# A change to a kernel

A Trainium2 kernel in raw Bass. Each change is traced through the code before it is run; then its result is given, and at the end why.

## The inputs

From the reference program:

~~~python
kernel_name = 'mk_adaln_attn_ffn_d1_seqx_r8_84e520'
~~~

The reference program's inputs, by name, type and shape:

~~~text
x: float32 [32, 32, 512]
itok_B_78_3631: int32 [32]
itok_Bx16_0_63: int32 [32, 16]
itok_B_207_1644: int32 [32]
L0_cond_log_dt: float32 [32]
L0_cond_C: float32 [32, 64, 2]
L0_cond_log_A_real: float32 [32, 64]
L0_cond_A_imag: float32 [32, 64]
L0_cond_D: float32 [32]
L0_attn_w_qkv: float32 [6144, 512]
L0_attn_w_dense: float32 [512, 4096]
L0_cond2_Wq: float32 [4096, 512]
L0_cond2_Wk: float32 [1024, 512]
L0_cond2_Wv: float32 [1024, 512]
L0_cond2_Wo: float32 [512, 4096]
L0_cond2_q_norm_w: float32 [128]
L0_cond2_k_norm_w: float32 [128]
L0_cond2_k_cache: float32 [64, 32, 8, 128]
L0_cond2_v_cache: float32 [64, 32, 8, 128]
L0_ffn_lora_A: float32 [8, 16, 512]
L0_ffn_lora_B: float32 [8, 512, 16]
L0_ffn_W: float32 [512, 512]
L0_ffn_bias: float32 [512]
L0_ffn_lora_weights: float32 [8]
~~~

## The kernel

This version passes the check below. Parts that the changes do not touch are left out, as marked.

~~~python
from contextlib import ExitStack
import numpy as np
import concourse.bass as bass
from concourse import mybir
F32 = mybir.dt.float32
F32R = mybir.dt.float32r
I32 = mybir.dt.int32
ALU = mybir.AluOpType
ACT = mybir.ActivationFunctionType
X = mybir.AxisListType.X
P = 128
B, S, E = 32, 32, 512
TOK = B * S
EC = E // P
TT = TOK // P
HALF = TOK // 2
HQ, HK, D = 32, 8, 128
G = HQ // HK
N_MODES = 64
# ... lines 20 to 25 left out
SCALE = float(D) ** -0.5
# ... lines 27 to 30 left out
TWO_PI = 2.0 * np.pi
ROUND = 1.5 * 2.0 ** 23
def split_const(v, bits, n):
    parts = []
    for _ in range(n - 1):
        e = int(np.floor(np.log2(abs(v))))
        q = 2.0 ** (e - bits + 1)
        h = float(np.round(v / q) * q)
        parts.append(h)
        v -= h
    return parts + [float(v)]
PI2 = split_const(TWO_PI, 12, 2)
LN2 = split_const(float(np.log(2.0)), 12, 2)
EXP_TERMS = [1.0 / 5040, 1.0 / 720, 1.0 / 120, 1.0 / 24, 1.0 / 6, 0.5, 1.0]
I_STEPS, J_STEPS = 16, 32
ANG = 2 * I_STEPS + J_STEPS + 2
# ... lines 47 to 55 stand in the diff
C_KEYPOS = C_CAUSAL + S
C_PART = C_KEYPOS + KEYS
C_RUNPAGE = C_PART + 1
C_RUNPOS = C_RUNPAGE + NPP
C_COLS = C_RUNPOS + 1
def constants():
    c = np.zeros((P, C_COLS), np.float32)
    p = np.arange(P)
    c[:, C_ID:C_ID + P] = np.eye(P)
    steps = np.concatenate([np.arange(I_STEPS) * J_STEPS, np.arange(I_STEPS) * J_STEPS, np.arange(J_STEPS), [1, 1]])
    c[:, C_LSTEP:C_LSTEP + ANG] = steps
# ... lines 67 to 74 stand in the diff
    c[:, C_CAUSAL:C_CAUSAL + S] = np.where(np.arange(S)[None, :] <= (p % S)[:, None], 0.0, -BIG)
    key_pos = np.full((RUN, NPP + 1, PSIZE // RUN), -BIG, np.float32)
    key_pos[:, :NPP] = np.arange(CACHE).reshape(NPP, RUN, PSIZE // RUN).transpose(1, 0, 2)
    c[:, C_KEYPOS:C_PART] = key_pos.reshape(1, KEYS)
    c[:, C_PART] = p
    per_page = PSIZE // RUN
    c[:, C_RUNPAGE:C_RUNPAGE + NPP] = np.arange(NPP)[None, :] % (P // per_page) == (p // per_page)[:, None]
    c[:, C_RUNPOS] = p % per_page
    return c
class Chain:
    def __init__(self, eng, sem):
        self.eng, self.sem, self.n = eng, sem, 0
    def __call__(self, instruction):
        self.n += 1
        instruction.then_inc(self.sem, 1)
        self.eng.wait_ge(self.sem, self.n)
def bc(ap, axis, shape):
    return ap.unsqueeze(axis).broadcast_to(shape)
def reduce_angle(step, v, ang, k, row_shift):
    step(v.scalar_tensor_tensor(out=k, in0=ang, scalar=1.0 / TWO_PI, in1=row_shift, op0=ALU.mult, op1=ALU.add))
    step(v.tensor_scalar(k, k, ROUND, ROUND, ALU.add, ALU.subtract))
    for part in PI2:
        step(v.scalar_tensor_tensor(out=ang, in0=k, scalar=-part, in1=ang, op0=ALU.mult, op1=ALU.add))
    step(v.scalar_tensor_tensor(out=ang, in0=row_shift, scalar=TWO_PI, in1=ang, op0=ALU.mult, op1=ALU.add))
    step(v.tensor_scalar(ang, ang, float(np.float32(3.1415925)), float(np.float32(-3.1415925)), ALU.min, ALU.max))
def accurate_exp(step, v, x, r, k, ki):
    step(v.tensor_scalar(x, x, -87.0, 88.0, ALU.max, ALU.min))
    step(v.tensor_scalar(k, x, 1.0 / float(np.log(2.0)), ROUND, ALU.mult, ALU.add))
    step(v.tensor_scalar(k, k, ROUND, None, ALU.subtract))
    step(v.scalar_tensor_tensor(out=r, in0=k, scalar=-LN2[0], in1=x, op0=ALU.mult, op1=ALU.add))
    step(v.scalar_tensor_tensor(out=r, in0=k, scalar=-LN2[1], in1=r, op0=ALU.mult, op1=ALU.add))
# ... lines 106 to 114 stand in the diff
        self.hi = ctx.enter_context(nc.sbuf_tensor("w_hi", [P, 2, EC, 5 * D], F32R))
        self.lo = ctx.enter_context(nc.sbuf_tensor("w_lo", [P, 2, EC, 5 * D], F32R))
HG = 8
# ... lines 118 to 124 stand in the diff
        ps = lambda name, shape: ctx.enter_context(nc.psum_tensor(name, shape, F32))
        sem = lambda name: ctx.enter_context(nc.semaphore(name))
# ... lines 127 to 133 stand in the diff
        ang = sb("ang", [P, S, NA])
        turns = sb("turns", [P, HG, NA])
        mag = sb("mag", [P, S, NA])
        coef = sb("coef", [P, S, I_STEPS])
        coef2 = sb("coef2", [P, HG, I_STEPS])
        kern = sb("kern", [I_STEPS, S, J_STEPS])
        skip_row = sb("skip_row", [1, S])
        zeros = sb("zeros", [S, P])
        u_rev = sb("u_rev", [P, 2 * EC - 1, S, B])
        toep = sb("toep", [P, TOEP, E])
        len_i = sb("len_i", [P, B], I32)
        len_f = sb("len_f", [P, B])
        keep = sb("keep", [P, EC, B])
        y = space[:, 0:NPP, :, :].rearrange("p n h s -> p (n h s)").rearrange("p (c b s) -> p c b s", c=EC, b=B)
        p_kern = ps("p_kern", [I_STEPS, GROUPS, E])
        p_conv = ps("p_conv", [P, 2, 4, EC, B])
        modes_in = sem("modes_in")
        cst_in = sem("cst_in")
        row_in = sem("row_in")
        zeros_ready = sem("zeros_ready")
        zeros_out = sem("zeros_out")
        decay_ready = sem("decay_ready")
# ... lines 156 to 165 stand in the diff
        angles_ready = sem("angles_ready")
        sines_ready = sem("sines_ready")
        coef_ready = sem("coef_ready")
        kern_done = sem("kern_done")
        kern_taken = sem("kern_taken")
        kern_ready = sem("kern_ready")
        kern_out = sem("kern_out")
        toep_in = [sem(f"toep_in{i}") for i in range(TOEP)]
        conv_done = sem("conv_done")
        y_ready = sem("y_ready")
        split_done = sem("split_done")
        v_weights_in = sem("v_weights_in")
        v_weights_hi = sem("v_weights_hi")
        v_weights_lo = sem("v_weights_lo")
        hi_ready = sem("hi_ready")
        d_re, d_im = tmp[:, 4, :], tmp[:, 5, :]
        lstep = cst[:, C_LSTEP:C_LSTEP + NA]
        group = lambda a, g: a[:, g * HG:(g + 1) * HG]
        flat = lambda a: a.rearrange("p h n -> p (h n)")
        y_flat = y[:, :, :, :].rearrange("p c b s -> p c (b s)")
        v_pieces = lambda q: [((2 * q + i) // EC, (2 * q + i) % EC) for i in range(2)]
        four_heads = lambda a, q: a.rearrange("p c (b s) -> p (c b) s", s=S)[:, :, 4 * q:4 * q + 4]
        kpad = io["kpad"]
        kp_rows = kpad.rearrange("(h m) -> h m", h=S)
        block = ctx.enter_context(nc.Block())
        @block.sync
        def _(sp):
            sp.dma_start(modes[:, :, :].rearrange("p i h -> p (i h)"), io["modes"]).then_inc(modes_in, 16)
            sp.dma_start(cst[:, :], io["cst"]).then_inc(cst_in, 16)
            sp.dma_start(skip_row[:, :], io["D"].rearrange("(o h) -> o h", o=1)).then_inc(row_in, 16)
            sp.dma_start(len_i[:, :], io["length"].partition_broadcast(P)).then_inc(row_in, 16)
            sp.dma_start(u_rev[:, EC - 1:, :, :].rearrange("p c s b -> p c (s b)"),
# ... lines 198 to 204 stand in the diff
                sp.dma_start(weights.raw[:, n, :, 0:E], w_qkv[:, :, at:at + E]).then_inc(v_weights_in, 16)
            sp.wait_ge(zeros_out, 16)
            def load(s_at, slot):
                win = kpad[bass.ds(s_at * (P + E) + 1, P + E - 1)]
# ... lines 209 to 242 stand in the diff
                tt(group(kern, g)[0:1, :, 0], group(kern, g)[0:1, :, 0], skip_row[:, g * HG:(g + 1) * HG], ALU.add).then_inc(kern_ready, 1)
        @block.scalar
# ... lines 245 to 264 stand in the diff
                nc.scalar.activation(four_heads(y_hi[:, :, :], q), four_heads(y_flat, q), ACT.Copy).then_inc(hi_ready, 1)
                if q < EC:
                    for n, c in v_pieces(q):
                        nc.scalar.activation(weights.hi[:, n, c, 0:E], weights.raw[:, n, c, 0:E], ACT.Copy).then_inc(v_weights_hi, 1)
        @block.vector
        def _(v):
            step = Chain(v, dve_step)
            v.memset(zeros[:, :], 0.0).then_inc(zeros_ready, 1)
            v.wait_ge(modes_in, 16)
# ... lines 274 to 284 stand in the diff
            reduce_angle(step, v, step_ang[:, :, :], step_turns[:, :, :],
                         bc(cst[:, C_SHIFT + NA:C_SHIFT + ANG], 2, [P, 2, S]))
            v.engine_nop().then_inc(step_angles_ready, 1)
            def angles(g):
                step(v.tensor_tensor(group(ang, g), bc(d_im[:, g * HG:(g + 1) * HG], 2, [P, HG, NA]),
                                     bc(lstep, 1, [P, HG, NA]), ALU.mult))
# ... lines 291 to 324 stand in the diff
                v.wait_ge(mag_ready, g + 1)
                step(v.tensor_tensor(ang[:, hs, :], ang[:, hs, :], mag[:, hs, :], ALU.mult))
                step(v.tensor_tensor(coef[:, hs, :], ang[:, hs, 0:I_STEPS], bc(alpha[:, hs], 2, [P, HG, I_STEPS]), ALU.mult))
                step(v.tensor_tensor(coef2[:, :, :], ang[:, hs, I_STEPS:2 * I_STEPS], bc(beta[:, hs], 2, [P, HG, I_STEPS]), ALU.mult))
                v.tensor_tensor(coef[:, hs, :], coef[:, hs, :], coef2[:, :, :], ALU.add).then_inc(coef_ready, 1)
            def mask_outputs(q):
                v.wait_ge(conv_done, 4 * q + 4)
                v.tensor_tensor(y[:, :, :, 4 * q:4 * q + 4].rearrange("p c b s -> p c s b"),
                                p_conv[:, q % 2, :, :, :].rearrange("p s c b -> p c s b"),
                                bc(keep[:, :, :], 2, [P, EC, 4, B]), ALU.mult).then_inc(y_ready, 1)
            def split_low(q):
                v.wait_ge(hi_ready, q + 1)
                v.tensor_tensor(four_heads(y_lo[:, :, :], q), four_heads(y_flat, q), four_heads(y_hi[:, :, :], q).bitcast(F32),
                                ALU.subtract).then_inc(split_done, 1)
# ... lines 339 to 342 left out
            for c in range(EC):
                step(v.tensor_scalar(keep[:, c, :], len_f[:, :], cst[:, C_LPOS + c:C_LPOS + c + 1], None, ALU.is_gt))
# ... lines 345 to 350 left out
            for q in range(1, S // 4):
                mask_outputs(q)
                split_low(q - 1)
                if q <= EC:
                    for n, c in v_pieces(q - 1):
                        v.wait_ge(v_weights_hi, n * EC + c + 1)
                        v.tensor_tensor(weights.lo[:, n, c, 0:E], weights.raw[:, n, c, 0:E],
                                        weights.hi[:, n, c, 0:E].bitcast(F32), ALU.subtract).then_inc(v_weights_lo, 1)
            split_low(S // 4 - 1)
        @block.tensor
        def _(pe):
            def kernels(g):
                pe.wait_ge(coef_ready, g + 1)
                for h in range(HG):
                    last = pe.matmul(p_kern[:, g, h * J_STEPS:(h + 1) * J_STEPS], coef[:, g * HG + h, :],
                                     ang[:, g * HG + h, 2 * I_STEPS:NA], start=True, stop=True)
# ... lines 367 to 380 left out
            for g in range(GROUPS):
                for s in range(g * HG, (g + 1) * HG):
                    convolve(s)
                    if s == KERNELS_AFTER.get(g + 2):
# ... lines 385 to 389 left out
def gqa(nc, io, cst, x_res, y_hi, y_lo, weights, tables):
    with ExitStack() as ctx:
        sb = lambda name, shape, dt=F32: ctx.enter_context(nc.sbuf_tensor(name, shape, dt))
        sem = lambda name: ctx.enter_context(nc.semaphore(name))
# ... lines 394 to 408 left out
        causal = cst[:, C_CAUSAL:C_CAUSAL + S]
# ... lines 410 to 420 left out
        x_hi_ready = sem("x_hi_ready")
        x_lo_ready = sem("x_lo_ready")
        scores_done = sem("scores_done")
        masked = sem("masked")
        top_ready = sem("top_ready")
        centred = sem("centred")
        exp_done = sem("exp_done")
        total_ready = sem("total_ready")
        inverse_ready = sem("inverse_ready")
        probs_ready = sem("probs_ready")
        unfolded = sem("unfolded")
        turned = sem("turned")
        val_done = sem("val_done")
        o_hi_ready = sem("o_hi_ready")
# ... lines 435 to 440 stand in the diff
        OT = 2 * EC
        w_qkv = io["w_qkv_t"].rearrange("(c p) n -> p c n", p=P)
        w_dense = io["w_dense_t"].rearrange("(m p) n -> p m n", p=P)
        w_next = io["w_vkq_t"].rearrange("(c p) n -> p c n", p=P)
        v_rows = io["v_attn"].rearrange("(t p) n -> p t n", p=P)
        heads = lambda body, eng: (body(0, True, False), body(1, False, False),
                                   _loop(eng, 2, HK - 1, lambda k: body(k, False, False)), body(HK - 1, False, True))
        second = lambda k: isinstance(k, int) and k == 1
        pick = lambda o, hf, j: o[:, :, :].rearrange("p g (hf bg j s) -> p hf j bg g s", hf=2, j=4, s=S)[:, hf, j]
        block = ctx.enter_context(nc.Block())
        @block.sync
        def _(sp):
            sp.dma_start(w_raw[:, :, 0:E], w_qkv[:, :, 0:E]).then_inc(w_in, 16)
            sp.dma_start(w_raw[:, :, E:5 * D], w_qkv[:, :, HQ * D:HQ * D + D]).then_inc(w_in, 16)
            sp.dma_start(wd_raw[:, :, :], w_dense[:, 0:G, :]).then_inc(wd_in, 16)
            for t in range(VT):
                sp.wait_ge(proj_taken, t + 1)
# ... lines 458 to 463 stand in the diff
                if not first:
                    sp.wait_ge(val_done, 2 * k)
                sp.dma_start(v_nat[:, :, :], v_rows[:, :, bass.ds(v_col, D)]).then_inc(v_in, 16)
                if last:
                    sp.wait_ge(w_lo_ready, EC * HK)
                    sp.dma_start(weights.raw[:, 0, :, 0:E], w_next[:, :, 0:E]).then_inc(w_next_in, 16)
                    sp.wait_ge(wd_lo_ready, G * HK)
                    sp.dma_start(weights.raw[:, 1, :, 0:E], w_next[:, :, E:2 * E]).then_inc(w_next_in, 16)
                else:
                    sp.wait_ge(w_lo_ready, EC * (k + 1))
                    sp.dma_start(w_raw[:, :, 0:E], w_qkv[:, :, bass.ds(q_col, E)]).then_inc(w_in, 16)
                    sp.dma_start(w_raw[:, :, E:5 * D], w_qkv[:, :, bass.ds(k_col, D)]).then_inc(w_in, 16)
                    sp.wait_ge(wd_lo_ready, G * (k + 1))
                    sp.dma_start(wd_raw[:, :, :], w_dense[:, bass.ds(d_row, G), :]).then_inc(wd_in, 16)
# ... lines 478 to 481 left out
        def _(act):
# ... lines 483 to 497 left out
            def exponentials(k, hf):
                act.wait_ge(centred, 2 * k + hf + 1)
                nc.scalar.activation(probs[:, hf, :, :], probs[:, hf, :, :], ACT.Exp).then_inc(exp_done, 1)
# ... lines 501 to 543 left out
            for i in range(OT):
                act.wait_ge(out_added, (HK - 1) * OT + i + 3)
                at = slice(i // EC * HALF, (i // EC + 1) * HALF)
                nc.scalar.activation(y_hi[:, i % EC, at], x_res[:, i % EC, at], ACT.Copy).then_inc(x_hi_ready, 1)
        @block.vector
        def _(v):
            flat = lambda a: a.rearrange("p a b -> p (a b)")
            def centre(k, hf):
# ... lines 552 to 555 left out
                v.scalar_tensor_tensor(out=probs[:, hf, :, :], in0=probs[:, hf, :, :], scalar=SCALE,
                                       in1=bc(causal, 1, [P, B // 2, S]), op0=ALU.mult, op1=ALU.add).then_inc(masked, 1)
# ... lines 558 to 560 left out
                v.tensor_tensor(probs[:, hf, :, :], probs[:, hf, :, :], bc(top[:, hf, :], 2, [P, B // 2, S]),
                                ALU.subtract).then_inc(centred, 1)
            def normalise(k, hf, first):
                n = 2 * k + hf + 1
                v.wait_ge(exp_done, n)
                v.tensor_reduce(total[:, hf, :], probs[:, hf, :, :], X, ALU.add).then_inc(total_ready, 1)
                v.wait_ge(total_ready, n)
                v.reciprocal(total[:, hf, :], total[:, hf, :]).then_inc(inverse_ready, 1)
                v.wait_ge(inverse_ready, n)
                v.tensor_tensor(probs[:, hf, :, :], probs[:, hf, :, :], bc(total[:, hf, :], 2, [P, B // 2, S]),
# ... lines 571 to 575 left out
            def add_out(k, i):
                v.wait_ge(out_done, k * OT + i + 1)
                at = x_res[:, i % EC, i // EC * HALF:(i // EC + 1) * HALF]
                v.tensor_tensor(at, at, p_proj[:, i % 2, :], ALU.add).then_inc(out_added, 1)
            def split_values(k, hf):
                for j in range(4):
                    v.wait_ge(o_hi_ready, 8 * k + 4 * hf + j + 1)
                    v.tensor_tensor(pick(o_lo, hf, j), p_val[:, j, :, :].rearrange("p bg (g s) -> p bg g s", s=S),
                                    pick(o_hi, hf, j).bitcast(F32), ALU.subtract).then_inc(o_lo_ready, 1)
            def split_w(k, c):
# ... lines 586 to 588 left out
                v.tensor_tensor(w_lo[:, c, cols], w_raw[:, c, cols], w_hi[:, c, cols].bitcast(F32), ALU.subtract).then_inc(w_lo_ready, 1)
            def split_wd(k):
                for c in range(G):
                    v.wait_ge(wd_hi_ready, G * k + c + 1)
                    v.tensor_tensor(wd_lo[:, c, :], wd_raw[:, c, :], wd_hi[:, c, :].bitcast(F32), ALU.subtract).then_inc(wd_lo_ready, 1)
            def body(k, first, last):
# ... lines 595 to 604 left out
                add = lambda i: add_out(k - 1, i)
# ... lines 606 to 608 left out
                add(0)
                centre(k, 1)
                add(1)
                split_w(k + 1, 0)
                add(2)
                normalise(k, 1, first)
                add(3)
                split_values(k, 0)
                add(4)
                split_w(k + 1, 1)
                split_w(k + 1, 2)
                add(5)
                split_w(k + 1, 3)
                add(6)
                add(7)
                if last:
                    split_wd(k)
                split_values(k, 1)
# ... lines 627 to 632 stand in the diff
                at = slice(i // EC * HALF, (i // EC + 1) * HALF)
                v.tensor_tensor(y_lo[:, i % EC, at], x_res[:, i % EC, at], y_hi[:, i % EC, at].bitcast(F32), ALU.subtract).then_inc(x_lo_ready, 1)
            for i in range(OT):
                add_out(HK - 1, i)
                if i >= 1:
                    split_x(i - 1)
            split_x(OT - 1)
        @block.tensor
        def _(pe):
            for t in range(VT):
                if t >= 2:
                    pe.wait_ge(proj_taken, t - 1)
                for c in range(EC):
                    at = slice(t % TT * P, (t % TT + 1) * P)
                    last_mm = three_pass(pe, p_proj[:, t % 2, :], y_hi[:, c, at], y_lo[:, c, at],
# ... lines 648 to 717 left out
def _loop(eng, start, end, body):
    with eng.Fori(start, end) as i:
# ... lines 720 to 722 left out
class PageTables:
    def __init__(self, ctx, nc):
        sb = lambda name, shape, dt=F32: ctx.enter_context(nc.sbuf_tensor(name, shape, dt))
# ... lines 726 to 735 left out
        sem = lambda name: ctx.enter_context(nc.semaphore(name))
# ... lines 737 to 764 left out
    def make_rows(self, v, cst):
# ... lines 766 to 772 left out
        v.tensor_tensor(pages, pages, bc(cst[:, C_RUNPAGE:C_RUNPAGE + NPP], 1, [P, B, NPP]), ALU.mult).then_inc(self.pages_ready, 1)
        v.wait_ge(self.pages_ready, 3)
        v.tensor_reduce(self.rows_f[:, :, :], self.pages_f[:, :].rearrange("p (b g n) -> p b g n", b=B, g=GATHERS), X, ALU.add).then_inc(self.pages_ready, 1)
        v.wait_ge(self.pages_ready, 4)
        v.tensor_scalar(self.rows[:, :, :], self.rows_f[:, :, :], float(PSIZE // RUN), cst[:, C_RUNPOS:C_RUNPOS + 1],
                        ALU.mult, ALU.add).then_inc(self.rows_ready, 1)
def cached_qkv(nc, io, cst, x_res, x_hi, x_lo, weights, tables):
    with ExitStack() as ctx:
        sb = lambda name, shape, dt=F32: ctx.enter_context(nc.sbuf_tensor(name, shape, dt))
        sem = lambda name: ctx.enter_context(nc.semaphore(name))
# ... lines 783 to 786 left out
        ang = sb("ang3", [P, 2, TT, D // 2])
# ... lines 788 to 796 left out
        stage = x_res[:, 2:4, :].rearrange("p c (i b h s) -> p (c i) b h s", i=2, b=4, h=4)
        v_out = sb("v3_out", [P, 2, E])
        p_tile = ctx.enter_context(nc.psum_tensor("p_tile", [P, 4, E], F32))
        p_turn = ctx.enter_context(nc.psum_tensor("p_turn", [P, 2, 4, P], F32))
        ident = cst[:, C_ID:C_ID + P]
# ... lines 802 to 824 left out
        pairs = lambda body, eng: (body(1, True, False), _loop(eng, 2, PAIRS - 1, lambda m: body(m, False, False)),
# ... lines 826 to 828 left out
        def _(sp):
# ... lines 830 to 833 left out
            for t in range(PAIR):
# ... lines 835 to 838 left out
                if t % 2 == 1 and t < TT:
                    c = t // 2
                    sp.dma_start(io["x_mid"].rearrange("(c p) n -> p c n", p=P)[:, c, :], x_res[:, c, :]).then_inc(x_kept, 16)
            def body(m, first, last):
                cols = [sp.snap((2 * m + 2 + i) * E) for i in range(2)]
                to = [sp.snap((2 * m - 2 + i) * P) for i in range(2)]
                for i in range(PAIR):
# ... lines 846 to 851 left out
                    if last and i == TT + 3:
                        sp.wait_ge(x_kept, 16 * EC)
                        sp.wait_ge(stored[0], 16 * ((m - 1) * PAIR // 4 + TT // 4 + 1))
                        tables.load_new(sp, 0, x_res[:, 0, :], tables.keys_0, tables.kq_in_0, qk)
# ... lines 856 to 863 left out
        def _(act):
            for t in range(PAIR):
                if t == TT:
                    act.wait_ge(angles3, 1)
                    nc.scalar.activation(ang[:, :, :, :], ang[:, :, :, :], ACT.Sin).then_inc(sines3, 1)
# ... lines 869 to 886 left out
            def body(m, first, last):
                for i in range(PAIR):
                    act.wait_ge(tile_done, m * PAIR + i + 1)
                    for h in range(4):
                        ins = nc.scalar.activation(squared[:, h, :], p_tile[:, i % 4, h * D:(h + 1) * D], ACT.Square,
                                                   accum_out=squares[:, i % 4, h:h + 1])
                    ins.then_inc(squares_ready, 1)
                    act.wait_ge(squares_ready, (m - 1) * PAIR + i + 1)
                    nc.scalar.activation(rms[:, i % 4, :], squares[:, i % 4, :], ACT.Sqrt, bias=eps[:, :], scale=1.0 / D).then_inc(rms_ready, 1)
# ... lines 896 to 905 left out
        def _(pool):
            def split_lo(n, slot, c):
                pool.wait_ge(hi_piece, (n - 1) * EC + c + 1)
                nc.gpsimd.tensor_tensor(w_lo[:, slot, c, :], w_raw[:, slot, c, :], w_hi[:, slot, c, :].bitcast(F32),
                                        ALU.subtract).then_inc(lo_piece, 1)
# ... lines 911 to 913 left out
            def rotate(m, i):
                pool.wait_ge(tile_taken, m * PAIR + i + 1)
                nc.gpsimd.tensor_tensor(part_a[:, i % 4, :, :], part_a[:, i % 4, :, :], part_b[:, i % 4, :, :],
                                        ALU.add).then_inc(rotated, 1)
# ... lines 918 to 933 left out
        def _(v):
# ... lines 935 to 942 left out
            tables.make_rows(v, cst)
            v.wait_ge(len_in, 16 * 6)
            step(v.tensor_copy(pos[:, :], len_i[:, :]))
            step(v.tensor_scalar(pos[:, :], pos[:, :], cst[:, C_SPOS:C_SPOS + 1], None, ALU.add))
# ... lines 947 to 949 left out
            for f in range(2):
                step(v.tensor_tensor(ang[:, f, :, :], bc(pos[:, :], 2, [P, TT, D // 2]),
                                     bc(cst[:, C_INVF:C_INVF + D // 2], 1, [P, TT, D // 2]), ALU.mult))
            flat = lambda a: a[:, :, :, :].rearrange("p f t d -> p f (t d)")
            reduce_angle(step, v, flat(ang), flat(turns), bc(quarter[:, :], 2, [P, 2, TT * D // 2]))
            v.engine_nop().then_inc(angles3, 1)
            step(v.tensor_scalar(norm_w[:, 0, :], norm_w[:, 0, :], -SCALE, None, ALU.mult))
            v.wait_ge(sines3, 1)
            for which in range(2):
                for f in range(2):
                    for hf in range(2):
                        at = slice(hf * D // 2, (hf + 1) * D // 2)
                        w = bc(norm_w[:, which, at], 1, [P, TT, D // 2])
                        step(v.tensor_tensor(rot[:, which, f, :, at], ang[:, f, :, :], w, ALU.mult))
                step(v.tensor_scalar(rot[:, which, 1, :, D // 2:D], rot[:, which, 1, :, D // 2:D], -1.0, None, ALU.mult))
            def scale_and_rotate(m, i, key):
# ... lines 966 to 968 left out
                v.reciprocal(inv_rms[:, i % 4, :], rms[:, i % 4, :]).then_inc(inv_ready, 1)
# ... lines 970 to 972 left out
                for h in range(4):
                    inv = inv_rms[:, i % 4, h:h + 1]
                    head = p_tile[:, i % 4, h * D:(h + 1) * D]
                    v.scalar_tensor_tensor(out=part_a[:, i % 4, h, :], in0=head, scalar=inv, in1=rot[:, key, 0, i % TT, :],
                                           op0=ALU.mult, op1=ALU.mult)
                    ins = v.scalar_tensor_tensor(out=halves(part_b[:, i % 4, h, :])[:, ::-1, :], in0=halves(head), scalar=inv,
                                                 in1=halves(rot[:, key, 1, i % TT, :]), op0=ALU.mult, op1=ALU.mult)
                ins.then_inc(tile_taken, 1)
# ... lines 981 to 1021 left out
class OutputWeights:
# ... lines 1023 to 1035 left out
    def split_first(self, v, g):
# ... lines 1037 to 1040 left out
        v.tensor_tensor(self.first_lo[:, :, at], raw, self.first_hi[:, :, at].bitcast(F32), ALU.subtract).then_inc(self.first_lo_ready, 1)
# ... lines 1042 to 1048 left out
def cached_attention(nc, io, cst, x_res, wo, tables):
    with ExitStack() as ctx:
        sb = lambda name, shape, dt=F32: ctx.enter_context(nc.sbuf_tensor(name, shape, dt))
        sem = lambda name: ctx.enter_context(nc.semaphore(name))
# ... lines 1053 to 1056 left out
        queries, outs = x_res[:, 0:2, :], x_res[:, 2:4, :]
# ... lines 1058 to 1074 left out
        ident = cst[:, C_ID:C_ID + P]
# ... lines 1076 to 1112 left out
        score_at = lambda n, part: p_score[:, FROM[n] + part.start:FROM[n] + part.stop]
# ... lines 1114 to 1119 left out
        both = lambda body, eng: (body(0, True), _loop(eng, 1, B // 2, lambda m: body(m, False)))
# ... lines 1121 to 1151 left out
        def _(pool):
            v_flat = v_pages.rearrange("o (t r) n -> (o t) (r n)", r=RUN)
            def gather(to, rows, source, done):
                pool.indirect_dma_start(to, None, source, bass.IndirectOffsetOnAxis(ap=rows, axis=0)).then_inc(done, 16)
# ... lines 1156 to 1181 left out
        def _(act):
# ... lines 1183 to 1194 left out
            def exponent(m, i):
                r = m * RB + i
                act.wait_ge(masked, r + 1)
                nc.scalar.activation(probs[:, i % 8, :], probs[:, i % 8, :], ACT.Exp, bias=low[:, i % 4:i % 4 + 1],
                                     scale=-1.0, accum_out=total[:, i % 4:i % 4 + 1]).then_inc(exp_done, 1)
# ... lines 1200 to 1254 left out
        def _(v):
            v.memset(pool_carrier[:, :], 1.0).then_inc(carrier_ready, 1)
            v.wait_ge(tables.len_ready, 1)
            def make_mask(m, slot):
                b = 2 * m + slot
                v.tensor_scalar(mask[:, slot, :], cst[:, C_KEYPOS:C_KEYPOS + KEYS], len_f[:, bass.ds(b, 1)], BIG,
                                ALU.is_ge, ALU.mult).then_inc(mask_ready, 1)
            def split_lo(m, i):
# ... lines 1263 to 1265 left out
                if k in QUERY_AT:
                    v.wait_ge(q_hi_ready, 4 * m + 2 * slot + (1 if k == 1 else 2))
                    v.tensor_tensor(q_lo[:, slot, QUERY_AT[k]], queries[:, slot, QUERY_AT[k]],
                                    q_hi[:, slot, QUERY_AT[k]].bitcast(F32), ALU.subtract).then_inc(q_lo_ready, 1)
                v.wait_ge(k_hi_ready, splits_to(m, i))
                v.tensor_tensor(in_runs(k_lo[:, i % 2, :]), of_head(keys[slot], k),
                                in_runs(k_hi[:, i % 2, :]).bitcast(F32), ALU.subtract).then_inc(k_lo_ready, 1)
            def mask_scores(m, i):
# ... lines 1274 to 1280 left out
                v.tensor_tensor_reduce(out=probs[:, i % 8, :], in0=score_at(i % 2, slice(0, KEYS)), in1=mask[:, i // HK, :],
                                       scale=1.0, scalar=3e38, op0=ALU.add, op1=ALU.min,
                                       accum_out=low[:, i % 4:i % 4 + 1]).then_inc(masked, 1)
            def normalise(m, i):
                r = m * RB + i
                v.wait_ge(exp_done, r + 1)
                v.reciprocal(inverse[:, i % 4:i % 4 + 1], total[:, i % 4:i % 4 + 1]).then_inc(inverse_ready, 1)
# ... lines 1288 to 1302 left out
            for g in range(G):
                v.wait_ge(wo_hi_ready, g + 1)
                v.tensor_tensor(wo.lo[:, 0, g, :], wo.raw[:, 0, g, :], wo.hi[:, 0, g, :].bitcast(F32), ALU.subtract).then_inc(wo_lo_ready, 1)
# ... lines 1306 to 1312 left out
        def _(pe):
            def scores(m, i):
# ... lines 1315 to 1323 left out
                def product(part):
                    if k == 0:
                        at = slice(part.start // RUN_KEYS * PSIZE // RUN, part.stop // RUN_KEYS * PSIZE // RUN)
                        return pe.matmul(score_at(i % 2, part), queries[:, slot, 0:P], keys[slot][:, :, 0, at], start=True, stop=True)
                    return three_pass(pe, score_at(i % 2, part), q_hi[:, slot, k * P:(k + 1) * P], q_lo[:, slot, k * P:(k + 1) * P],
                                      k_hi[:, i % 2, part], k_lo[:, i % 2, part], True, True)
# ... lines 1330 to 1381 left out
def output_ffn(nc, io, x_res, wo):
    with ExitStack() as ctx:
        sb = lambda name, shape, dt=F32: ctx.enter_context(nc.sbuf_tensor(name, shape, dt))
        sem = lambda name: ctx.enter_context(nc.semaphore(name))
# ... lines 1386 to 1425 left out
        heads = lambda body, eng: (body(0, True, False), _loop(eng, 1, PAIRS - 1, lambda m: body(m, False, False)),
# ... lines 1427 to 1429 left out
        def _(sp):
            sp.wait_ge(wo.out_ready, B)
            wo.store_batch(sp, io["o_new"], x_res[:, 2:4, :], B - 1, 1)
# ... lines 1433 to 1438 left out
            sp.dma_start(lora_c[:, :], bc(lw, 1, [LORA_N, RANK]).unsqueeze(2), allow_slow_non_contiguous=True).then_inc(ffn_in, 16)
# ... lines 1440 to 1451 left out
            sp.dma_start(x_res[:, :, :], io["x_mid"].rearrange("(c p) n -> p c n", p=P)).then_inc(x_back, 16)
            _loop(sp, 1, PAIRS - 1, lambda m: body(m, False, False))
            rows = io["out_t"].rearrange("(c p) n -> p c n", p=P)
            for i in range(OT):
                sp.wait_ge(final_ready, i + 1)
                sp.dma_start(rows[:, i % EC, tokens[i // EC]], x_res[:, i % EC, tokens[i // EC]]).then_inc(final_out, 16)
            sp.wait_ge(final_out, 16 * OT)
        @block.scalar
        def _(act):
# ... lines 1461 to 1482 left out
            wo.take_values(nc, act, x_res[:, 2:4, :], 1, B - 1)
# ... lines 1484 to 1493 left out
        def _(pool):
            def split_lo(m, slot):
                pool.wait_ge(w_hi_ready, 2 * m + slot)
                nc.gpsimd.tensor_tensor(w_lo[:, slot, :, :], w_raw[:, slot, :, :], w_hi[:, slot, :, :].bitcast(F32),
                                        ALU.subtract).then_inc(w_lo_ready, 1)
# ... lines 1499 to 1504 left out
        def _(v):
            def split_o(k, slot, hf):
                v.wait_ge(o_hi_ready, 2 * k + hf)
                v.tensor_tensor(o_lo[:, halves[hf], :], o_raw[slot][:, halves[hf], :], o_hi[:, halves[hf], :].bitcast(F32),
                                ALU.subtract).then_inc(o_lo_ready, 1)
            def split_y(i):
                v.wait_ge(y_hi_ready, i + 1)
                v.tensor_tensor(y_part(o_lo, i), y3[:, i % EC, tokens[i // EC]], y_part(o_hi, i).bitcast(F32),
                                ALU.subtract).then_inc(y_lo_ready, 1)
# ... lines 1514 to 1518 left out
            def body(m, first, last):
                for slot in range(2):
                    k = 2 * m + slot
                    for i in range(OT):
# ... lines 1523 to 1526 left out
                        else:
                            v.tensor_tensor(at, at, p_out[:, i % 4, :], ALU.add).then_inc(out_added, 1)
                        if first and slot == 1 and i == 0:
                            scale_lora()
                        if last and slot == 1:
                            if i < EC:
                                v.wait_ge(ffn_hi_ready, 1)
                                v.tensor_tensor(w_lo[:, 0, i, :], w_ffn[:, i, :], w_hi[:, 0, i, :].bitcast(F32), ALU.subtract).then_inc(ffn_lo_ready, 1)
# ... lines 1535 to 1544 left out
            v.tensor_tensor(w_ffn[:, :, :], w_ffn[:, :, :], p_lora[:, :, :], ALU.add).then_inc(ffn_ready, 1)
# ... lines 1546 to 1550 left out
            for i in range(OT):
                v.wait_ge(ffn_done, i + 1)
                at = x_res[:, i % EC, tokens[i // EC]]
                v.scalar_tensor_tensor(out=at, in0=p_out[:, i % 4, :], scalar=bias[:, i % EC:i % EC + 1], in1=at,
                                       op0=ALU.add, op1=ALU.add).then_inc(final_ready, 1)
# ... lines 1556 to 1592 left out
                for c in range(EC):
                    to = slice(i % EC * P, (i % EC + 1) * P)
                    mm = three_pass(pe, p_out[:, i % 4, :], w_hi[:, 0, c, to], w_lo[:, 0, c, to],
                                    y_part(o_hi, i // EC * EC + c), y_part(o_lo, i // EC * EC + c), c == 0, c == EC - 1)
                mm.then_inc(ffn_done, 1)
def layouts(inputs):
    def lay(a):
        return np.ascontiguousarray(a)
    x = np.asarray(inputs["x"])
    u = x.transpose(2, 1, 0).reshape(EC, P, S * B)[:, ::-1]
    wqkv = np.asarray(inputs["L0_attn_w_qkv"]).T
    c = np.asarray(inputs["L0_cond_C"])
    return {
        "xT": lay(x.reshape(TOK, E).T),
        "u_rev": lay(u.reshape(E, S * B)),
# ... lines 1608 to 1614 stand in the diff
        "w_vkq_t": lay(np.concatenate([inputs["L0_cond2_Wv"], inputs["L0_cond2_Wk"], inputs["L0_cond2_Wq"]]).T),
        "cache_len": lay(inputs["itok_B_207_1644"]),
        "block_table": lay(np.asarray(inputs["itok_Bx16_0_63"]).reshape(B * NPP)),
        "q_norm": lay(inputs["L0_cond2_q_norm_w"]),
        "k_norm": lay(inputs["L0_cond2_k_norm_w"]),
        "k_pages": lay(np.asarray(inputs["L0_cond2_k_cache"]).transpose(0, 3, 2, 1).reshape(PAGES, D, HK * PSIZE)),
        "v_pages": lay(np.asarray(inputs["L0_cond2_v_cache"]).reshape(PAGES, RUN, PSIZE // RUN, HK * D).transpose(0, 2, 1, 3).reshape(PAGES, PSIZE, HK * D)),
        "w_o_t": lay(np.asarray(inputs["L0_cond2_Wo"]).T),
        "lora_a": lay(np.asarray(inputs["L0_ffn_lora_A"]).reshape(LORA_N * RANK, E)),
        "lora_b_t": lay(np.asarray(inputs["L0_ffn_lora_B"]).transpose(0, 2, 1).reshape(LORA_N * RANK, E)),
        "lora_w": lay(inputs["L0_ffn_lora_weights"]),
        "w_ffn_t": lay(np.asarray(inputs["L0_ffn_W"]).T),
        "bias": lay(inputs["L0_ffn_bias"]),
        "cst": constants(),
    }
def build(nc, io):
    io["kpad"] = nc.dram_tensor("kpad", (S * (P + E),), F32, kind="Internal").ap()
# ... lines 1632 to 1636 left out
    with ExitStack() as ctx:
        cst = ctx.enter_context(nc.sbuf_tensor("cst", [P, C_COLS], F32))
        x_res = ctx.enter_context(nc.sbuf_tensor("x_res", [P, EC, TOK], F32))
        tables = PageTables(ctx, nc)
        with ExitStack() as ctx2:
# ... lines 1642 to 1644 left out
            ssm_conv(nc, io, cst, x_res, y_hi, y_lo, weights, tables.keys_0)
            gqa(nc, io, cst, x_res, y_hi, y_lo, weights, tables)
            cached_qkv(nc, io, cst, x_res, y_hi, y_lo, weights, tables)
        wo = OutputWeights(ctx, nc)
        cached_attention(nc, io, cst, x_res, wo, tables)
        output_ffn(nc, io, x_res, wo)
def kernel(**inputs):
# ... lines 1652 to 1654 left out
    arrays, io = {}, {}
    for name, a in layouts(inputs).items():
        arrays[f"in_{name}"] = a
        io[name] = nc.dram_tensor(f"in_{name}", a.shape, mybir.dt.from_np(a.dtype), kind="ExternalInput").ap()
# ... lines 1659 to 1661 left out
    return np.ascontiguousarray(r.results[0]["out_t"].T).reshape(B, S, E)
~~~

## The check

Each version is built for the chip and then run in the instruction-level simulator with its race detector on. The run must end, and the outputs must be finite and agree with the reference within bounds. A version can fail by a data race, a semaphore race, a deadlock, NaN or inf, wrong values, a read of memory that it has not written, or a refusal by the build. The simulator fills memory that was never written with NaN and refuses most reads of bytes that still belong to an earlier tile.

## Change 1, to the kernel above

~~~diff
--- before.py
+++ after.py
@@ -47,9 +47,8 @@
 C_ID = 0
 C_LSTEP = C_ID + P
 C_SHIFT = C_LSTEP + ANG
-C_RE = C_SHIFT + ANG
-C_IM = C_RE + 1
-C_LPOS = C_IM + 1
+C_TURN = C_SHIFT + ANG
+C_LPOS = C_TURN + 1
 C_INVF = C_LPOS + EC
 C_SPOS = C_INVF + D // 2
 C_CAUSAL = C_SPOS + 1
@@ -67,8 +66,8 @@
     c[:, C_SHIFT:C_SHIFT + I_STEPS] = 0.25
     c[:64, C_SHIFT + 2 * I_STEPS:C_SHIFT + ANG - 2] = 0.25
     c[:, C_SHIFT + ANG - 2] = 0.25
-    c[:64, C_RE] = 1
-    c[64:, C_IM] = 1
+    c[:64, C_TURN] = 2
+    c[64:, C_TURN] = -2
     c[:, C_LPOS:C_LPOS + EC] = p[:, None] + P * np.arange(EC)
     c[:, C_INVF:C_INVF + D // 2] = np.float32(1.0) / np.float32(THETA) ** (np.arange(0, D, 2, dtype=np.float32) / np.float32(D))
     c[:, C_SPOS] = p % S
@@ -106,9 +105,24 @@
     step(v.tensor_scalar(x, r, EXP_TERMS[0], None, ALU.mult))
     for term in EXP_TERMS[1:]:
         step(v.scalar_tensor_tensor(out=x, in0=x, scalar=term, in1=r, op0=ALU.add, op1=ALU.mult))
-    step(v.tensor_scalar(ki, k, 127.0, None, ALU.add))
-    step(v.tensor_scalar(ki, ki, 23, None, ALU.logical_shift_left))
+    step(v.tensor_scalar(ki, k, 127.0, 2.0 ** 23, ALU.add, ALU.mult))
     step(v.scalar_tensor_tensor(out=x, in0=x, scalar=1.0, in1=ki.bitcast(F32), op0=ALU.add, op1=ALU.mult))
+def reduce_exponent(step, v, x, r, k):
+    step(v.tensor_scalar(r, x, -87.0, 88.0, ALU.max, ALU.min))
+    step(v.tensor_scalar(k, r, 1.0 / float(np.log(2.0)), ROUND, ALU.mult, ALU.add))
+    step(v.tensor_scalar(k, k, ROUND, None, ALU.subtract))
+    for part in LN2:
+        step(v.scalar_tensor_tensor(out=r, in0=k, scalar=-part, in1=r, op0=ALU.mult, op1=ALU.add))
+def finish_exp(step, eng, x, r, k, ki, square, pair):
+    step(eng.tensor_tensor(square, r, r, ALU.mult))
+    step(eng.tensor_scalar(x, square, EXP_TERMS[0], None, ALU.mult))
+    for odd, even in ((1, 2), (3, 4), (5, 6)):
+        step(eng.tensor_scalar(pair, r, EXP_TERMS[odd], EXP_TERMS[even], ALU.mult, ALU.add))
+        step(eng.tensor_tensor(x, x, pair, ALU.add))
+        step(eng.tensor_tensor(x, x, square if even < 6 else r, ALU.mult))
+    step(eng.tensor_scalar(ki, k, 127.0, 2.0 ** 23, ALU.add, ALU.mult))
+    step(eng.tensor_scalar(x, x, 1.0, None, ALU.add))
+    step(eng.tensor_tensor(x, x, ki.bitcast(F32), ALU.mult))
 class Weights:
     def __init__(self, ctx, nc):
         self.raw = ctx.enter_context(nc.sbuf_tensor("w_raw", [P, 2, EC, 5 * D], F32))
@@ -118,7 +132,7 @@
 GROUPS = S // HG
 NA = ANG - 2
 TOEP = 7
-KERNELS_AFTER = {2: 5, 3: 11}
+KERNELS_AFTER = {2: 5, 3: 13}
 def ssm_conv(nc, io, cst, x_res, y_hi, y_lo, weights, space):
     with ExitStack() as ctx:
         sb = lambda name, shape, dt=F32: ctx.enter_context(nc.sbuf_tensor(name, shape, dt))
@@ -127,7 +141,10 @@
         modes = sb("modes", [P, 5, S])
         expo = sb("expo", [P, 3, S])
         tmp = sb("tmp", [P, 10, S])
-        ratio = sb("ratio", [P, 6, S])
+        parts = sb("parts", [P, 2, S])
+        ratio = sb("ratio", [P, 2, S])
+        norm = sb("norm", [P, S])
+        pool_tmp = sb("pool_tmp", [P, 2, S])
         tmpi = sb("tmpi", [P, 3, S], I32)
         step_ang = sb("step_ang", [P, 2, S])
         step_turns = sb("step_turns", [P, 2, S])
@@ -156,10 +173,11 @@
         mag_ready = sem("mag_ready")
         pool_step = sem("pool_step_conv")
         norm_ready = sem("norm_ready")
+        decay_reduced = sem("decay_reduced")
+        decay_exp_ready = sem("decay_exp_ready")
         ratio_ready = sem("ratio_ready")
         u_in = sem("u_in")
         u_cleared = sem("u_cleared")
-        x_in = sem("x_in")
         dve_step = sem("dve_step_conv")
         step_angles_ready = sem("step_angles_ready")
         step_sines_ready = sem("step_sines_ready")
@@ -198,7 +216,6 @@
                          io["u_rev"].rearrange("(c p) n -> p c n", p=P)).then_inc(u_in, 16)
             sp.wait_ge(zeros_ready, 1)
             sp.dma_start(kp_rows[:, 0:P], zeros[:, :]).then_inc(zeros_out, 16)
-            sp.dma_start(x_res[:, :, :], io["xT"].rearrange("(c p) n -> p c n", p=P)).then_inc(x_in, 16)
             w_qkv = io["w_qkv_t"].rearrange("(c p) n -> p c n", p=P)
             for n in range(2):
                 at = (HQ + HK) * D + n * E
@@ -209,34 +226,32 @@
                 win = bass.AP(tensor=win.tensor, offset=win.offset, ap=[[1, P], [1, E]])
                 sp.dma_start(toep[:, slot, :], win).then_inc(toep_in[slot], 16)
             for g in range(GROUPS):
-                sp.wait_ge(kern_ready, g + 1)
-                sp.dma_start(kp_rows[g * HG:(g + 1) * HG, P:P + E].rearrange("h (i j) -> i h j", i=I_STEPS),
-                             group(kern, g)).then_inc(kern_out, 16)
                 sp.wait_ge(kern_out, 16 * g + 16)
                 for s in range(g * HG, (g + 1) * HG):
                     if s >= TOEP:
                         sp.wait_ge(conv_done, s - TOEP + 1)
                     load(s, s % TOEP)
-            sp.wait_ge(x_in, 16)
         @block.gpsimd
         def _(pool):
             step = Chain(pool, pool_step)
             tt = nc.gpsimd.tensor_tensor
-            n_re, n_im, norm, t0, t1 = (ratio[:, i, :] for i in range(5))
-            a_re, aim, c_re, c_im = tmp[:, 6, :], modes[:, 2, :], modes[:, 3, :], modes[:, 4, :]
+            c_both, a_both = modes[:, 3:5, :], modes[:, 1:3, :]
             nc.gpsimd.memset(u_rev[:, 0:EC - 1, :, :], 0.0).then_inc(u_cleared, 1)
             pool.wait_ge(modes_in, 16)
+            pool.wait_ge(cst_in, 16)
+            step(tt(c_both[:, 0, :], c_both[:, 0, :], cst[:, C_TURN:C_TURN + 1].broadcast_to([P, S]), ALU.mult))
+            step(tt(c_both[:, 1, :], c_both[:, 1, :], c_both[:, 1, :], ALU.add))
             pool.wait_ge(decay_ready, 1)
-            step(tt(t0, a_re, a_re, ALU.mult))
-            step(tt(t1, aim, aim, ALU.mult))
-            step(tt(norm, t0, t1, ALU.add))
-            pool.engine_nop().then_inc(norm_ready, 1)
-            step(tt(t0, c_re, a_re, ALU.mult))
-            step(tt(t1, c_im, aim, ALU.mult))
-            step(tt(n_re, t0, t1, ALU.add))
-            step(tt(t0, c_im, a_re, ALU.mult))
-            step(tt(t1, c_re, aim, ALU.mult))
-            tt(n_im, t0, t1, ALU.subtract).then_inc(ratio_ready, 1)
+            step(tt(parts[:, :, :], a_both, a_both, ALU.mult))
+            step(tt(norm[:, :], parts[:, 0, :], parts[:, 1, :], ALU.add))
+            step(tt(parts[:, :, :], c_both, a_both, ALU.mult))
+            step(tt(ratio[:, 0, :], parts[:, 0, :], parts[:, 1, :], ALU.add))
+            step(tt(parts[:, :, :], c_both[:, ::-1, :], a_both, ALU.mult))
+            step(tt(ratio[:, 1, :], parts[:, 0, :], parts[:, 1, :], ALU.subtract))
+            pool.engine_nop().then_inc(ratio_ready, 1)
+            pool.wait_ge(decay_reduced, 1)
+            finish_exp(step, nc.gpsimd, expo[:, 2, :], tmp[:, 6, :], tmp[:, 7, :], tmpi[:, 2, :], pool_tmp[:, 0, :], pool_tmp[:, 1, :])
+            pool.engine_nop().then_inc(decay_exp_ready, 1)
             pool.wait_ge(row_in, 32)
             for g in range(GROUPS):
                 pool.wait_ge(kern_taken, g + 1)
@@ -245,20 +260,31 @@
         def _(act):
             act.wait_ge(cst_in, 16)
             act.wait_ge(decay_ready, 1)
-            for h in range(S):
-                ins = nc.scalar.activation(mag[:, h, :], lstep, ACT.Exp, scale=d_re[:, h:h + 1])
-                if h % HG == HG - 1:
-                    ins.then_inc(mag_ready, 1)
-            act.wait_ge(step_angles_ready, 1)
-            nc.scalar.activation(step_ang[:, :, :], step_ang[:, :, :], ACT.Sin).then_inc(step_sines_ready, 1)
-            def take_kernel(g):
+            def decays(g):
+                for h in range(g * HG, (g + 1) * HG):
+                    ins = nc.scalar.activation(mag[:, h, :], lstep, ACT.Exp, scale=d_re[:, h:h + 1])
+                ins.then_inc(mag_ready, 1)
+            def sines(g):
+                act.wait_ge(angles_ready, g + 1)
+                nc.scalar.activation(group(ang, g), group(ang, g), ACT.Sin).then_inc(sines_ready, 1)
+            def store_kernel(g):
                 act.wait_ge(kern_done, g + 1)
                 nc.scalar.activation(group(kern, g).rearrange("i h j -> i (h j)"), p_kern[:, g, 0:HG * J_STEPS],
                                      ACT.Copy).then_inc(kern_taken, 1)
-            for g in range(GROUPS):
-                act.wait_ge(angles_ready, g + 1)
-                nc.scalar.activation(group(ang, g), group(ang, g), ACT.Sin).then_inc(sines_ready, 1)
-                take_kernel(g)
+                act.wait_ge(kern_ready, g + 1)
+                act.dma_start(kp_rows[g * HG:(g + 1) * HG, P:P + E].rearrange("h (i j) -> i h j", i=I_STEPS),
+                              group(kern, g)).then_inc(kern_out, 16)
+            decays(0)
+            decays(1)
+            act.wait_ge(step_angles_ready, 1)
+            nc.scalar.activation(step_ang[:, :, :], step_ang[:, :, :], ACT.Sin).then_inc(step_sines_ready, 1)
+            sines(0)
+            decays(2)
+            store_kernel(0)
+            decays(3)
+            for g in range(1, GROUPS):
+                sines(g)
+                store_kernel(g)
             act.wait_ge(v_weights_in, 32)
             for q in range(S // 4):
                 act.wait_ge(y_ready, q + 1)
@@ -274,11 +300,13 @@
             step(v.tensor_copy(expo[:, 0:2, :], modes[:, 0:2, :]))
             accurate_exp(step, v, expo[:, 0:2, :], tmp[:, 0:2, :], tmp[:, 2:4, :], tmpi[:, 0:2, :])
             dt, ea, aim = expo[:, 0, :], expo[:, 1, :], modes[:, 2, :]
-            a_re = tmp[:, 6, :]
+            a_re = modes[:, 1, :]
             step(v.tensor_scalar(a_re, ea, -1.0, None, ALU.mult))
             step(v.tensor_tensor(d_re, a_re, dt, ALU.mult))
             v.tensor_tensor(d_im, aim, dt, ALU.mult).then_inc(decay_ready, 1)
             v.wait_ge(decay_ready, 1)
+            reduce_exponent(step, v, d_re, tmp[:, 6, :], tmp[:, 7, :])
+            v.engine_nop().then_inc(decay_reduced, 1)
             v.wait_ge(cst_in, 16)
             for f in range(2):
                 step(v.tensor_copy(step_ang[:, f, :], d_im))
@@ -291,34 +319,19 @@
                 reduce_angle(step, v, group(ang, g), turns[:, :, :], bc(cst[:, C_SHIFT:C_SHIFT + NA], 1, [P, HG, NA]))
                 v.engine_nop().then_inc(angles_ready, 1)
             angles(0)
-            step(v.tensor_copy(expo[:, 2, :], d_re))
-            accurate_exp(step, v, expo[:, 2, :], tmp[:, 0, :], tmp[:, 1, :], tmpi[:, 2, :])
-            e_re, e_im, t0, t1 = tmp[:, 0, :], tmp[:, 1, :], tmp[:, 2, :], tmp[:, 3, :]
-            inv, q_re, q_im = tmp[:, 9, :], ratio[:, 5, :], ratio[:, 2, :]
-            v.wait_ge(norm_ready, 1)
-            step(v.reciprocal(inv, ratio[:, 2, :]))
+            inv, ct, e, products, alpha, beta = tmp[:, 0, :], tmp[:, 1:3, :], step_ang, expo[:, 0:2, :], tmp[:, 8, :], tmp[:, 9, :]
             v.wait_ge(ratio_ready, 1)
-            step(v.tensor_tensor(q_re, ratio[:, 0, :], inv, ALU.mult))
-            step(v.tensor_tensor(q_im, ratio[:, 1, :], inv, ALU.mult))
+            step(v.reciprocal(inv, norm[:, :]))
+            step(v.tensor_tensor(ct, ratio[:, :, :], bc(inv, 1, [P, 2, S]), ALU.mult))
             v.wait_ge(step_sines_ready, 1)
-            step(v.tensor_tensor(e_re, expo[:, 2, :], step_ang[:, 0, :], ALU.mult))
-            step(v.tensor_tensor(e_im, expo[:, 2, :], step_ang[:, 1, :], ALU.mult))
-            step(v.tensor_scalar(e_re, e_re, -1.0, None, ALU.add))
-            n_re, n_im, ct_re, ct_im = tmp[:, 7, :], tmp[:, 8, :], ratio[:, 0, :], ratio[:, 1, :]
-            step(v.tensor_tensor(t0, q_re, e_re, ALU.mult))
-            step(v.tensor_tensor(t1, q_im, e_im, ALU.mult))
-            step(v.tensor_tensor(ct_re, t0, t1, ALU.subtract))
-            step(v.tensor_tensor(t0, q_re, e_im, ALU.mult))
-            step(v.tensor_tensor(t1, q_im, e_re, ALU.mult))
-            step(v.tensor_tensor(ct_im, t0, t1, ALU.add))
-            re_row, im_row = cst[:, C_RE:C_RE + 1], cst[:, C_IM:C_IM + 1]
-            alpha, beta = n_re, n_im
-            step(v.tensor_scalar(t0, ct_re, re_row, 2.0, ALU.mult, ALU.mult))
-            step(v.tensor_scalar(t1, ct_im, im_row, -2.0, ALU.mult, ALU.mult))
-            step(v.tensor_tensor(alpha, t0, t1, ALU.add))
-            step(v.tensor_scalar(t0, ct_im, re_row, -2.0, ALU.mult, ALU.mult))
-            step(v.tensor_scalar(t1, ct_re, im_row, -2.0, ALU.mult, ALU.mult))
-            step(v.tensor_tensor(beta, t0, t1, ALU.add))
+            v.wait_ge(decay_exp_ready, 1)
+            step(v.tensor_tensor(e[:, :, :], bc(expo[:, 2, :], 1, [P, 2, S]), step_ang[:, :, :], ALU.mult))
+            step(v.tensor_scalar(e[:, 0, :], e[:, 0, :], -1.0, None, ALU.add))
+            step(v.tensor_tensor(products, ct, e[:, :, :], ALU.mult))
+            step(v.tensor_tensor(alpha, products[:, 0, :], products[:, 1, :], ALU.subtract))
+            step(v.tensor_tensor(products, ct, e[:, ::-1, :], ALU.mult))
+            step(v.scalar_tensor_tensor(out=beta, in0=products[:, 0, :], scalar=-1.0, in1=products[:, 1, :],
+                                        op0=ALU.mult, op1=ALU.subtract))
             def finish(g):
                 hs = slice(g * HG, (g + 1) * HG)
                 v.wait_ge(sines_ready, g + 1)
@@ -435,6 +448,7 @@
         o_lo_ready = sem("o_lo_ready")
         out_done = sem("out_done")
         out_added = sem("out_added")
+        x_in = sem("x_in")
         NV = 2
         VT = NV * TT
         QT = 2 * (G + 1)
@@ -458,6 +472,7 @@
                 sp.dma_start(v_rows[:, t % TT, t // TT * E:(t // TT + 1) * E], v_out[:, t % 2, :]).then_inc(v_stored[t % 2], 16)
             for i in range(2):
                 sp.wait_ge(v_stored[i], 16 * VT // 2)
+            sp.dma_start(x_res[:, :, :], io["xT"].rearrange("(c p) n -> p c n", p=P)).then_inc(x_in, 16)
             def body(k, first, last):
                 q_col, k_col, v_col = sp.snap(k * (G * D) + G * D), sp.snap(k * D + (HQ + 1) * D), sp.snap(k * D)
                 d_row = sp.snap(k * G + G)
@@ -627,6 +642,7 @@
             v.memset(top[:, :, :], 0.0).then_inc(out_added, 2)
             for c in range(EC):
                 split_w(0, c)
+            v.wait_ge(x_in, 16)
             heads(body, v)
             def split_x(i):
                 v.wait_ge(x_hi_ready, i + 1)
@@ -1608,7 +1624,7 @@
         "length": lay(inputs["itok_B_78_3631"]),
         "modes": lay(np.concatenate([np.stack([np.broadcast_to(np.asarray(inputs["L0_cond_log_dt"])[None, :], (N_MODES, S)),
                                                np.asarray(inputs["L0_cond_log_A_real"]).T, np.asarray(inputs["L0_cond_A_imag"]).T,
-                                               c[..., 0].T, c[..., 1].T], axis=1).reshape(N_MODES, 5 * S)] * 2)),
+                                               c[..., part].T, c[..., 1 - part].T], axis=1).reshape(N_MODES, 5 * S) for part in range(2)])),
         "D": lay(inputs["L0_cond_D"]),
         "w_qkv_t": lay(wqkv),
         "w_dense_t": lay(np.asarray(inputs["L0_attn_w_dense"]).T),
~~~

### Trace

1. Hunks in order.
 - Constants: `C_RE`/`C_IM` become one column `C_TURN` (2, then -2); later columns shift by one.
 - `accurate_exp`: the shift is replaced by a multiply with 2^23. New `reduce_exponent` and `finish_exp`.
 - `KERNELS_AFTER` 3: 11 becomes 13.
 - Buffers: `ratio` shrinks; `parts`, `norm`, `pool_tmp` are added.
 - Semaphores: `decay_reduced` and `decay_exp_ready` are added; `x_in` moves to `gqa`.
 - sync: the `x_res` load and its wait leave; the `kpad` store with `kern_out` leaves, while `sp.wait_ge(kern_out, 16 * g + 16)` stays.
 - gpsimd: works on pairs in `modes`, then the exponential.
 - scalar: decays are split by group; `store_kernel` now issues the DMA.
 - vector: `a_re` lies in `modes[:, 1]`; new algebra for alpha and beta.
 - gqa: `x_res` load after `v_stored`, and a vector wait. `layouts`: c is swapped in the second half.

2. Exponent bits. k runs from about -126 to 127, so k+127 lies in 1..254. 254 * 2^23 = 2130706432, below 2^31 and exact in fp32. The int32 write therefore yields the same bits as the shift.

3. `finish_exp`, with s = r*r. Start T0 s. Pass (1,2) gives T0r^4+T1r^3+T2r^2. Pass (3,4) adds T3 r + T4 and multiplies by s. Pass (5,6) adds T5 r + T6 and multiplies by r, because `even < 6` is false. The result is T0r^7+...+T6 r, the same polynomial; 1 is added and the scale applied. Each operation is under `step`, so Pool producers are waited on. All operands are SBUF.

4. Does the rotation by `C_TURN` hold? Rows 0-63: c0 = 2c_re, c1 = 2c_im; alpha = 2ct_re, beta = -2ct_im, as before. Rows 64-127: slot 0 holds c_im times -2, slot 1 holds 2c_re, so C' = 2i*C. Then alpha = -2ct_im and beta = -2ct_re, matching the old im rows. `ratio[:, 1]` = c1*a_re - c0*aim equals the old `n_im`. Values agree.

5. `modes[:, 1]` hazards. Vector copies `modes[:, 0:2]` into `expo` under `step`, then overwrites slot 1. Pool reads it only after `pool.wait_ge(decay_ready, 1)`, whose increment follows the stepped write. Pool's earlier writes touch slots 3 and 4 only, after `modes_in` and `cst_in`. This is ordered.

6. `tmp` and `expo`. Pool reads `tmp[:, 6]` and `tmp[:, 7]` after `decay_reduced`; vector afterwards uses slots 0, 1:3, 8, 9 and still d_im in 5. Pool writes `expo[:, 2]`; vector writes `expo[:, 0:2]` as `products` and reads slot 2 after `v.wait_ge(decay_exp_ready, 1)`. `step_ang` is rewritten after `step_sines_ready`. `norm` and `ratio` are read after `ratio_ready`, signalled behind the last stepped write. No overlap remains.

7. Scalar queue and deadlock. `decays(0)`, `decays(1)`, the step Sin, `sines(0)`, `decays(2)`, `store_kernel(0)`. The last waits `kern_done` 1, which needs `coef_ready` 1, hence `sines_ready` 1 and `mag_ready` 1, both already issued. `kern_ready` 1 comes from Pool after `kern_taken` 1, already incremented. No cycle for g=0; the later groups keep the same shape, and kernels(2) after convolve(5) needs only group 0 in `kpad`, kernels(3) after convolve(13) only group 1.

8. `kern_out`: what did the old queue guarantee? The old sync loop issued store g, then waited 16g+16, and only then reached store g+1. One DMA at a time was in flight on the semaphore. The new scalar code runs `act.dma_start(...).then_inc(kern_out, 16)` for g=0, then `sines(1)`, then `store_kernel(1)`, with waits on `angles_ready` 2, `kern_done` 2 and `kern_ready` 2. None is a wait on `kern_out`.

9. Does another path force DMA 0 to land before DMA 1 is issued? `kern_done` 2 comes from kernels(1). The tensor loop fetches `KERNELS_AFTER.get(g + 2)`, keys 2 and 3 only, so kernels 0 and 1 stand before convolve(0), outside that loop. kernels(1) waits `coef_ready` 2, from vector `finish(1)`, which waits `sines_ready` 2 and `mag_ready` 2. Pool's wait is `kern_taken`. The first instructions that depend on `kern_out` are the loads for s=0 onward. The order in which vector calls angles and finish is in left-out lines, but a wait there on a convolution before finish(1) would be needed to close this, and `mask_outputs(0)` needs `conv_done` 4; the printed lines show no such gate. So both stores can be outstanding.

10. Count it. Sync waits for `kern_out` >= 16 to load slots from rows of group 0. With stores 0 and 1 both in flight, the 16 can be, for example, 10 increments of store 0 and 6 of store 1. The Trainium skill's DMA page says completion is not FIFO per issuing engine, and that two DMAs in flight sharing a semaphore let such a wait pass before the first has landed. Both being on the ACT queue does not order them. `load(0, 0)` could then read `kpad` bytes not yet written. Store 2 needs kernels(2) after convolve(5), gated only by that same wait of 16, so the wait for 32 has the same trouble with stores 1 and 2.

11. Comparison with the rest of the kernel: `toep_in[slot]` and `v_stored[t % 2]` give each in-flight slot its own semaphore, while `row_in` and `v_weights_in` are waited only at their full totals. `kern_out` is now the exception: waited at partial totals with overlapping DMAs.

12. `x_res`. The load is now in gqa after `v_stored`; vector's first `add_out` comes in `heads(body, v)` behind `v.wait_ge(x_in, 16)`, and scalar reads of `x_res` follow `out_added`. `x_in` has a single DMA. The wait follows `split_w(0, c)`, whose inputs are loaded before it; the taker of the projections is in left-out lines. No fault is visible.

13. Space and names: additions of 2, 1 and 2 rows of S against a `ratio` smaller by 4 rows, so the growth is negligible. `C_RE` has no printed remaining use. The ACT-issued store is a plain fp32 copy, legal for that queue.

14. Weighing. Arithmetic and buffer reuse hold. The fault is `kern_out`: the wait at 16 can be met by increments of store 0 and store 1. It exists by ordering on every schedule, even where timing keeps the stores apart; a detector working on order should report it as a semaphore race, ahead of the possible stale `kpad` read. The forecast is a semaphore race, with leftover doubt about the left-out vector and tensor lines.

Verdict before the run: it fails with a semaphore race (chance of passing: 22 in 100).

### Result

The version failed with a semaphore race.

~~~text
SemaphoreRace: Activation (I-234) increments semaphore 134:kern_out from 16 to 32 and is not ordered after SP (I-63)'s wait for it >= 16, which can be met by Activation (I-220) (incremented it to 16) and also by this update: on hardware the wait may pass after either.
~~~

## Trying a fix

Step 10 found this. SP (I-63) is the wait for `kern_out` >= 16; Activation (I-220) is store 0's increment to 16 and Activation (I-234) store 1's to 32. Each group's store needs its own semaphore, as step 11's comparison suggests; this keeps the new stores overlapping.

~~~diff
--- before.py
+++ after.py
@@ -188,5 +188,5 @@
         kern_taken = sem("kern_taken")
         kern_ready = sem("kern_ready")
-        kern_out = sem("kern_out")
+        kern_out = [sem(f"kern_out{g}") for g in range(GROUPS)]
         toep_in = [sem(f"toep_in{i}") for i in range(TOEP)]
         conv_done = sem("conv_done")
@@ -227,5 +227,5 @@
                 sp.dma_start(toep[:, slot, :], win).then_inc(toep_in[slot], 16)
             for g in range(GROUPS):
-                sp.wait_ge(kern_out, 16 * g + 16)
+                sp.wait_ge(kern_out[g], 16)
                 for s in range(g * HG, (g + 1) * HG):
                     if s >= TOEP:
@@ -274,5 +274,5 @@
                 act.wait_ge(kern_ready, g + 1)
                 act.dma_start(kp_rows[g * HG:(g + 1) * HG, P:P + E].rearrange("h (i j) -> i h j", i=I_STEPS),
-                              group(kern, g)).then_inc(kern_out, 16)
+                              group(kern, g)).then_inc(kern_out[g], 16)
             decays(0)
             decays(1)
~~~

Each of the four semaphores now receives one DMA's 16 increments, so no other store can meet its wait, and each load follows its own group's full landing. Three more semaphores are held; number 134 in the message suggests room below 256. Left-out uses of `kern_out` are unlikely. What remains is a fault the race hid, in the new arithmetic, the moved `x_res` load or the left-out vector order; steps 2 to 7 and 12 make that unlikely. Chance of passing: 88 in 100.

The patched version passed the check.

The pass confirms that the count of one store no longer stands in for another's; the patched version was not run on a chip. It cures the fault and keeps the stores overlapping, at the price of three more semaphores. "each group's store needs its own semaphore" is too strong: two alternating by group would do, as store g+2 waits on convolutions that need group g's rows, or a scalar wait on the previous store. Neither was run, and the first rests on tensor lines that are partly left out.

## Why change 1 failed

An increment that a wait does not count is safe if ordered after that wait or after the increments it counted; by the Trainium skill's DMA page, sharing the scalar queue gives neither. Before the change, `sp.wait_ge(kern_out, 16 * g + 16)` stood on the issuing queue, ahead of store g+1. A chip could be harmed: `load` may read `kpad` bytes of group 0 that have not landed. No run shown here produced such stale data.

The trace in hindsight. The forecast before the first run was right. Steps 8 to 10 decided it, and they hold. One line of step 4 is wrong as worded: `ratio[:, 1]` has the form of the old `n_im` but not its value, since c is now doubled and, in rows 64-127, turned; the alpha and beta it gives do match the old ones. The recounts hold: 254 * 2^23 = 2130706432, 10 + 6 = 16, five rows of S added against four removed. Step 9 rested partly on left-out vector and tensor lines ("kernels 0 and 1 stand before convolve(0)"). The message settles its doubt, since it reports the second increment as not ordered after the wait. Step 10's trouble at the wait for 32 is not named by the message; the repair covers it as well. The patched version shows no second failure, which supports steps 2 to 7 and 12 for the simulator.

To carry over. When DMA issues move to another queue while the partial-count wait stays behind, check whether that wait was what kept one DMA at a time on the semaphore. If the next DMA's increments are ordered neither after that wait nor after the increments it counts, the shared count no longer identifies which transfer landed.
